# A change to a kernel

A Trainium2 kernel in Tile for eight cores. Each change is traced through the code before it is run; then its result is given, and at the end why.

## The inputs

From the reference program:

~~~python
kernel_name = 'mk_adj_preln_d1_adj_1024_bb4573'
def setup_float32(seed: int = 0):
    np.random.seed(seed)
    _w = jnp.asarray
    def _rec_inputs():
        import jax
        import jax.numpy as jnp
        _gk = jax.random.key(0)
        x = -0.0002928 + 1 * jax.random.normal(jax.random.fold_in(_gk, 1), (2708, 1024), jnp.float32)
        _a = jax.random.bernoulli(jax.random.fold_in(_gk, 2), 0.0014771, (2708, 2708))
        _af = _a.astype(jnp.float32)
        adj = _af
        return x, adj
    x, adj = _rec_inputs()
    def _L0_gnn_setup():
        import jax, jax.numpy as jnp
        import numpy as np
        import math
        SENT_DIM = 1024
        N_SENT = 4096
        key = jax.random.key(0)
        ks = jax.random.split(key, 8)
        D = SENT_DIM
        s = 1.0 / math.sqrt(D)
        return {'sent_embed': jax.random.normal(ks[0], (N_SENT, D), dtype=jnp.float32), 'adj_tensor': jax.random.randint(ks[1], (N_SENT, N_SENT), 0, 2).astype(jnp.float32), 'W_q': jax.random.uniform(ks[2], (D, D), jnp.float32, -s, s), 'b_q': jax.random.uniform(ks[3], (D,), jnp.float32, -s, s), 'W_k': jax.random.uniform(ks[4], (D, D), jnp.float32, -s, s), 'b_k': jax.random.uniform(ks[5], (D,), jnp.float32, -s, s), 'W_v': jax.random.uniform(ks[6], (D, D), jnp.float32, -s, s), 'b_v': jax.random.uniform(ks[7], (D,), jnp.float32, -s, s)}
    _L0_gnn_all = _L0_gnn_setup()
    _L0_gnn_in = {k: v for k, v in _L0_gnn_all.items() if k in ('W_q', 'b_q', 'W_k', 'b_k', 'W_v', 'b_v', )}
    del _L0_gnn_all
    return {
        "x": x,
        "adj": adj,
        "L0_gnn_W_q": _L0_gnn_in["W_q"],
        "L0_gnn_b_q": _L0_gnn_in["b_q"],
        "L0_gnn_W_k": _L0_gnn_in["W_k"],
        "L0_gnn_b_k": _L0_gnn_in["b_k"],
        "L0_gnn_W_v": _L0_gnn_in["W_v"],
        "L0_gnn_b_v": _L0_gnn_in["b_v"],
    }
def setup_inputs():
    return {k: jnp.asarray(v).astype(jnp.bfloat16) for k, v in setup_float32(0).items()}
~~~

## The kernel

This version passes the check below.

~~~python
import contextlib
import functools
import itertools
import concourse.bass as bass
import concourse.tile as tile
from concourse import mybir
from concourse.masks import make_identity
from concourse.replica_groups import CoreAddress, get_dma_mask_from_physical, logical_to_physical_core_id
BF = mybir.dt.bfloat16
F32 = mybir.dt.float32
ACT = mybir.ActivationFunctionType
ALU = mybir.AluOpType
ENG = mybir.EngineType
AX = mybir.AxisListType
N, D, C = 2708, 1024, 8
MA = 272
WL = 256
OL, OX = WL // 8, 128 - WL // 8
PEN = 10000.0
SC = 1.0 / PEN
NI = 84
NB = 22
R2 = N - 8 * NI
DUP = 2048 - R2
LAST = 8 * NI - 128
VOID = 96
NS = 2048 + 8 * NI
GROUPS = [list(range(8))]
CHUNKS = [(i * 512, 512, i * 512) for i in range(4)] + [
    (2048 + DUP, 6 * NI - DUP, 2048), (2048 + 6 * NI, 2 * NI, R2 + 6 * NI)]
def input_shard_spec():
    return {"L0_gnn_W_q": (None, ("core_a", "core_b")), "L0_gnn_W_k": (None, "hbm")}
def kernel(tc, ins, outs):
    nc = tc.nc
    x, adj, out = ins["x"], ins["adj"], outs[0]
    wq, wk, wv = ins["L0_gnn_W_q"], ins["L0_gnn_W_k"], ins["L0_gnn_W_v"]
    bq, bk, bv = ins["L0_gnn_b_q"], ins["L0_gnn_b_k"], ins["L0_gnn_b_v"]
    with (
        tc.sbuf_pool(name="big", bufs=1) as big,
        tc.sbuf_pool(name="mix", bufs=1) as mix,
        tc.sbuf_pool(name="hpool", bufs=1) as hpool,
        tc.psum_pool(name="pz", bufs=1) as pz,
        tc.psum_pool(name="pa", bufs=1) as pa,
        tc.psum_pool(name="pm", bufs=1) as pm,
    ):
        hT_all = hpool.tile([128, 2, 8, 8, 128], BF, name="hT_all", offset=0)
        hT2_x = hpool.tile([128, 8 * NI + 96, 8], BF, name="hT2_x", offset=32768)
        hT2_all = hT2_x[:, 0:8 * NI].rearrange("p (r f) c -> p r f c", r=8)
        V_all = big.tile([128, 2, 8, D], BF, name="V_all")
        V2_all = big.tile([128, 8, 6, 128], BF, name="V2_all")
        V2_own = big.tile([128, 6, 128], BF, name="V2_own")
        WvO = big.tile([128, 8, 128], BF, name="WvO")
        bvo = big.tile([128, 128], BF, name="bvo")
        GT = big.tile([128, 8, 2, 128], BF, name="GT")
        GT2 = big.tile([128, 8, NI], BF, name="GT2")
        adjT = big.tile([128, NB, NI], BF, name="adjT")
        adj_i = big.tile([NI, N], BF, name="adji")
        adj_t = [big.tile([128, N], BF, name="adj0"), None]
        x_t = [big.tile([128, D], BF, name=f"x{t}") for t in range(2)]
        x_i = big.tile([NI, D], BF, name="xi")
        r_t = big.tile([128, 4], F32, name="r_t")
        rbc = big.tile([128, NI], F32, name="rbc")
        ident = big.tile([128, 128], BF, name="ident")
        identf = big.tile([128, 128], F32, name="identf")
        ones = big.tile([128, 128], BF, name="ones")
        eps = big.tile([128, 1], F32, name="eps")
        bqk = big.tile([16, 128], BF, name="bqk")
        bT = big.tile([128, 16], BF, name="bT")
        prod = big.tile([128, 8], F32, name="prod")
        cc = big.tile([128, 1], F32, name="cc")
        chl = big.tile([128, 2], BF, name="chl")
        onesf = big.tile([128, 1], F32, name="onesf")
        sq0 = big.tile([128, 1], F32, name="sq0")
        uw = big.tile([128, 1], F32, name="uw")
        ru = big.tile([128, 4], F32, name="ru")
        dru = big.tile([128, NI], F32, name="dru")
        w32 = big.tile([128, 8], F32, name="w32")
        w32s = big.tile([128, 8], F32, name="w32s")
        early_cm = tc.sbuf_pool(name="early", bufs=1)
        early = early_cm.__enter__()
        M_a = early.tile([128, 8, MA], BF, name="M_a")
        M_b = early.tile([128, 8, 512], BF, name="M_b")
        M_c = early.tile([128, 8, 256], BF, name="M_c")
        WvT = early.tile([128, 8, WL], BF, name="WvT")
        WvX = early.tile([128, 8, 8, OX], BF, name="WvX")
        wvx_own = early.tile([128, 8, OX], BF, name="wvx_own")
        wv_t = [mix.tile([128, D], BF, name=f"wv{e}", offset=2048 * e) for e in range(2)]
        wv_s = early.tile([OX, D], BF, name="wvs")
        bvb = early.tile([128, D], BF, name="bvb")
        hT = [early.tile([128, 8, 128], BF, name=f"hT{t}") for t in range(2)]
        hT_i = early.tile([128, NI, 8], BF, name="hTi")
        wk_t = early.tile([128, 8, 512], BF, name="wk")
        wq_t = early.tile([128, 8, 256], BF, name="wq")
        own_a = early.tile([128, MA], BF, name="own_a")
        own_c = early.tile([128, 256], BF, name="own_c")
        own_b = early.tile([128, 512], BF, name="own_b")
        u_all = early.tile([128, 8, 128], BF, name="u_all")
        own_u = early.tile([128, 128], BF, name="own_u")
        hu = early.tile([128, D], BF, name="hu")
        turn = itertools.count()
        def bank():
            return pz.tile([128, 512], F32, name=f"zp{next(turn) % 5}")
        def bank16():
            return bank()[:].bitcast(BF)
        make_identity(nc, ident[:])
        nc.vector.memset(ones[:], 1.0)
        nc.vector.memset(eps[:], 1e-5)
        nc.vector.memset(onesf[:], 1.0)
        wqr, wkr = wq.rearrange("(k p) m -> p k m", p=128), wk.rearrange("(k p) m -> p k m", p=128)
        def load_wk(k, n=2):
            nc.sync.dma_start(out=wk_t[:, k:k + n], in_=wkr[:, k:k + n])
        def load_wq(k):
            nc.sync.dma_start(out=wq_t[:, k:k + 4], in_=wqr[:, k:k + 4])
        nc.scalar.dma_start(out=bqk[8:16], in_=bk.rearrange("(k p) -> k p", p=128))
        load_wq(0)
        load_wk(0)
        nc.scalar.dma_start(out=bqk[0:8], in_=bq.rearrange("(k p) -> k p", p=128))
        load_wk(2)
        load_wq(4)
        pid = nc.sync.partition_id()
        nc.sync.dma_start(out=x_t[0][:], in_=x[bass.ds(pid * 128, 128), :])
        load_wk(4, 1)
        load_wk(5, 1)
        load_wk(6)
        nc.sync.dma_start(out=x_t[1][:], in_=x[bass.ds(pid * 128 + 1024, 128), :])
        for e in range(2):
            nc.sync.dma_start(out=wv_t[e][:], in_=wv[e * 128:(e + 1) * 128, :])
        nc.sync.dma_start(out=wv_s[:], in_=wv[bass.ds(pid * OX + WL, OX), :])
        nc.sync.dma_start(out=x_i[:], in_=x[bass.ds(pid * NI + R2, NI), :])
        gpid = nc.gpsimd.partition_id()
        gr2i = gpid * NI + R2
        nc.vector.memset(own_a[:], 0.0)
        with contextlib.ExitStack() as stack:
            stack.enter_context(tc.manual_schedule(engines={ENG.PE, ENG.DVE, ENG.Activation, ENG.Pool}))
            shared = [hT_all[:], hT2_all[:], M_a[:], M_c[:], M_b[:], u_all[:], WvX[:]]
            colv_scope = stack.enter_context(contextlib.ExitStack())
            with contextlib.ExitStack() as col_scope:
                col = col_scope.enter_context(tc.collective(replica_groups=GROUPS, shared_outs=shared, sems=8))
                s_h, s_m, s_w = col.sems[0:3], col.sems[3:7], col.sems[7]
                xn, mvs = {}, {}
                sts = {}
                def half_stats(src, n, tag, i):
                    if i == 0:
                        sts[tag] = early.tile([128, 2, 6], F32, name="st" + tag)
                    nc.vector.bn_stats(out=sts[tag][0:n, i, :], in_=src[:, i * 512:(i + 1) * 512])
                def aggregate(n, tag):
                    mvs[tag] = early.tile([128, 2], F32, name="mv" + tag)
                    nc.vector.bn_aggr(out=mvs[tag][0:n], in_=sts[tag][0:n].rearrange("p a b -> p (a b)"))
                def stats(src, n, tag):
                    half_stats(src, n, tag, 0)
                    half_stats(src, n, tag, 1)
                    aggregate(n, tag)
                sds = {}
                def deviation(n, tag):
                    sds[tag] = early.tile([128, 1], F32, name="sd" + tag)
                    nc.scalar.activation(sds[tag][0:n], mvs[tag][0:n, 1:2], ACT.Sqrt, bias=eps[0:n])
                def normalize(src, n, tag):
                    mv = mvs[tag]
                    if tag not in sds:
                        deviation(n, tag)
                    sd = sds[tag]
                    xn[tag] = early.tile([128, D], BF, name="rows", bufs=3)
                    nc.vector.reciprocal(sd[0:n], sd[0:n])
                    nc.vector.tensor_scalar(xn[tag][0:n], src, mv[0:n, 0:1], sd[0:n], ALU.subtract, ALU.mult)
                def h_T(n, tag):
                    tp = bank16().rearrange("p (k f) -> p k f", f=128)
                    for k in range(8):
                        nc.tensor.transpose(tp[:, k, 0:n], xn[tag][0:n, k * 128:(k + 1) * 128], ident[0:n, 0:n])
                    return tp
                def h_keep(dst, n, tp):
                    nc.vector.tensor_relu(dst[:], tp[:, :, 0:n])
                def wv_T(e, between=None):
                    tp = bank16().rearrange("p (k f) -> p k f", f=128)
                    for k in range(8):
                        nc.tensor.transpose(tp[:, k, :], wv_t[e][:, k * 128:(k + 1) * 128], ident[:])
                    es = slice(e * 128, (e + 1) * 128)
                    if between is None:
                        nc.scalar.copy(WvT[:, :, es], tp[:])
                        return
                    nc.scalar.copy(WvT[:, 0:4, es], tp[:, 0:4])
                    between()
                    nc.scalar.copy(WvT[:, 4:8, es], tp[:, 4:8])
                def send_h(t):
                    if t == 2:
                        col.remote_dma_broadcast_einops(
                            hT2_all[:].rearrange("p r f c -> p r (f c)"), hT_i[:].rearrange("p f c -> p (f c)"),
                            remote_sem=s_h[t], repeat="R p f -> S p R f")
                        return
                    col.remote_dma_broadcast_einops(
                        hT_all[:, t].rearrange("p r c f -> p r (c f)"),
                        hT[t][:].rearrange("p c f -> p (c f)"),
                        remote_sem=s_h[t], repeat="R p f -> S p R f")
                V_own = [early.tile([128, D], BF, name=f"vown{t}") for t in range(2)]
                def v_part(t, hf):
                    vp = bank()
                    for k in range(8):
                        nc.tensor.matmul(vp[:, 0:4 * OX], hT[t][:, k, :], WvX[:, 4 * hf:4 * hf + 4, k, :],
                                         start=(k == 0), stop=(k == 7))
                    return vp
                def v_keep(t, c0, c1, r0, r1, vp):
                    n = (r1 - r0) * (c1 - c0)
                    b0 = r0 * OL if c0 == 0 else WL + r0 * OX
                    nc.vector.tensor_tensor(
                        V_own[t][:].rearrange("p (r c) -> p r c", c=128)[:, r0:r1, c0:c1],
                        vp[:, 0:n].rearrange("p (r c) -> p r c", c=c1 - c0),
                        bvb[:, b0:b0 + n].rearrange("p (r c) -> p r c", c=c1 - c0), ALU.add)
                def send_v(t):
                    colv.remote_dma_broadcast_einops(
                        V_all[:, t], V_own[t][:], remote_sem=colv.sems[t], repeat="R p f -> S p R f")
                def warm(n):
                    wp = pm.tile([128, 512], F32, name="misc")
                    for i in range(n):
                        nc.tensor.matmul(wp[:, 0:512], ones[:], ones[:].unsqueeze(1).to_broadcast([128, 4, 128]),
                                         start=True, stop=True)
                nc.scalar.activation(sq0[:], eps[:], ACT.Sqrt)
                warm(8)
                ppid = nc.tensor.partition_id()
                w_col = nc.tensor.snap(ppid // 2 * 128, min_val=0, max_val=384)
                u_col = nc.tensor.snap(ppid % 2 * 128, min_val=0, max_val=128)
                mp = [pa.tile([128, 512], F32, name=f"av{hf}") for hf in range(2)]
                up = pm.tile([128, 512], F32, name="misc")
                def m_part(k):
                    for q in range(2):
                        lhsT = wq_t[:, k, q * 128:(q + 1) * 128]
                        nc.tensor.matmul(mp[q][:], lhsT, wk_t[:, k, :], start=(k == 0), stop=(k == 7))
                def bias():
                    bp = bank16()
                    nc.tensor.transpose(bp[:, 0:16], bqk[:], ident[0:16, 0:16])
                    nc.vector.tensor_copy(bT[:], bp[:, 0:16])
                def uw_part(k):
                    nc.tensor.matmul(up[:, k:k + 1], wk_t[:, k, bass.ds(w_col, 128)], bT[:, k:k + 1],
                                     start=True, stop=True)
                for k in range(3):
                    m_part(k)
                bias()
                m_part(3)
                for k in range(4):
                    uw_part(k)
                for k in range(4, 8):
                    m_part(k)
                for k in range(4, 8):
                    uw_part(k)
                stats(x_t[0][:], 128, "0")
                normalize(x_t[0][:], 128, "0")
                half_stats(x_t[1][:], 128, "1", 0)
                nc.vector.tensor_reduce(uw[:], up[:, 0:8], AX.X, ALU.add)
                nc.vector.tensor_copy(own_a[:, 2:3], uw[:])
                nc.vector.tensor_tensor(own_a[:, 3:4], uw[:], own_a[:, 2:3], ALU.subtract)
                for dst, c0, n in ((own_a[:, 16:MA], 0, 128), (own_c[:], 128, 128), (own_b[:], 256, 256)):
                    for q in range(2):
                        nc.scalar.copy(dst[:, q * n:(q + 1) * n], mp[q][:, c0:c0 + n])
                half_stats(x_t[1][:], 128, "1", 1)
                aggregate(128, "1")
                col.remote_dma_broadcast_einops(M_a[:], own_a[:], remote_sem=s_m[0], repeat="R p f -> S p R f")
                col.remote_dma_broadcast_einops(M_c[:], own_c[:], remote_sem=s_m[1], repeat="R p f -> S p R f")
                col.remote_dma_broadcast_einops(M_b[:], own_b[:], remote_sem=s_m[2], repeat="R p f -> S p R f")
                nc.gpsimd.dma_start(out=bvb[:], in_=bv[:].partition_broadcast(128))
                t0 = h_T(128, "0")
                nc.scalar.activation(hT[0][:, 0:4], t0[:, 0:4], ACT.Relu)
                nc.vector.tensor_relu(hT[0][:, 4:8], t0[:, 4:8])
                wv_T(0, lambda: deviation(128, "1"))
                normalize(x_t[1][:], 128, "1")
                wv_T(1)
                v00, v10 = (pa.tile([128, 512], F32, name=f"av{i}") for i in range(2))
                def v_local(t, vp, c0, c1):
                    for k in range(8):
                        nc.tensor.matmul(vp[:, c0:c1], hT[t][:, k, :], WvT[:, k, c0:c1], start=(k == 0), stop=(k == 7))
                tp = bank16().rearrange("p (k f) -> p k f", f=128)
                for k in range(8):
                    nc.tensor.transpose(tp[:, k, 0:OX], wv_s[:, k * 128:(k + 1) * 128], ident[0:OX, 0:OX])
                nc.scalar.copy(wvx_own[:], tp[:, :, 0:OX])
                ur = bank()
                for k in range(8):
                    nc.tensor.matmul(ur[:, 0:128], bT[:, 8 + k:9 + k].to_broadcast([128, 128]),
                                     wq_t[:, k, bass.ds(u_col, 128)], start=(k == 0), stop=(k == 7))
                v_local(0, v00, 0, 128)
                t1 = h_T(128, "1")
                for ks in (slice(0, 4), slice(4, 8)):
                    nc.vector.tensor_relu(hT[1][:, ks], t1[:, ks])
                nc.vector.tensor_copy(own_u[:], ur[:, 0:128])
                v_local(0, v00, 128, 256)
                stats(x_i[:], NI, "i")
                normalize(x_i[:], NI, "i")
                col.remote_dma_broadcast_einops(
                    WvX[:].rearrange("p r k e -> p r (k e)"), wvx_own[:].rearrange("p k e -> p (k e)"),
                    remote_sem=s_w, repeat="R p f -> S p R f")
                col.remote_dma_broadcast_einops(u_all[:], own_u[:], remote_sem=s_m[3], repeat="R p f -> S p R f")
                send_h(0)
                nc.gpsimd.dma_start(out=adj_t[0][:], in_=adj[bass.ds(gpid * 128, 128), :])
                send_h(1)
                v_local(1, v10, 0, 256)
                for i, M in enumerate((M_a, M_c, M_b)):
                    col.wait_inc(s_m[i], 16, acquire=[M[:]])
                nc.vector.tensor_tensor(w32[:].rearrange("p (h m) -> p m h", h=2),
                                        M_a[:, :, 2].rearrange("p (m h) -> p m h", h=2),
                                        M_a[:, :, 3].rearrange("p (m h) -> p m h", h=2), ALU.add)
                nc.vector.tensor_scalar(w32s[:], w32[:], SC / 32, None, ALU.mult)
                nc.vector.tensor_scalar(w32[:], w32[:], 1.0 / 32, None, ALU.mult)
                nc.vector.tensor_tensor_reduce(
                    prod[:], bT[:, 0:8], bT[:, 8:16], 1.0, 0.0, ALU.mult, ALU.add, accum_out=cc[:])
                nc.vector.tensor_copy(chl[:, 0:1], cc[:])
                nc.vector.tensor_tensor(chl[:, 1:2], cc[:], chl[:, 0:1], ALU.subtract)
                nc.vector.tensor_copy(identf[:], ident[:])
                def M_lhsT(k, m):
                    src, q, j = (k // 2) * 2 + m // 4, k % 2, m % 4
                    if j < 2:
                        return (M_a[:, src, 16:MA], M_c[:, src])[j][:, q * 128:(q + 1) * 128]
                    return M_b[:, src, q * 256 + (j - 2) * 128:q * 256 + (j - 1) * 128]
                for i, m in enumerate((0, 4, 1, 5, 2, 3, 6, 7)):
                    if i == 4:
                        tp_i = h_T(NI, "i")
                        nc.vector.tensor_relu(hT_i[:].rearrange("p f c -> p c f"), tp_i[:, :, 0:NI])
                        send_h(2)
                        nc.gpsimd.dma_start(out=adj_i[:], in_=adj[bass.ds(gr2i, NI), :])
                        adj_t[1] = mix.tile([128, N], BF, name="adj1", offset=0)
                        nc.gpsimd.dma_start(out=adj_t[1][:], in_=adj[bass.ds(gpid * 128 + 1024, 128), :])
                        nc.gpsimd.tensor_copy(WvO[:, :, 0:OL], WvT[:, :, bass.ds(gpid * OL, OL)])
                        nc.gpsimd.tensor_copy(WvO[:, :, OL:128], wvx_own[:])
                        nc.gpsimd.tensor_copy(bvo[:, 0:OL], bvb[:, bass.ds(gpid * OL, OL)])
                        nc.gpsimd.tensor_copy(bvo[:, OL:128], bvb[:, bass.ds(gpid * OX + WL, OX)])
                        col.wait_inc(s_m[3], 16, acquire=[u_all[:]])
                        col.wait_inc(s_w, 16, acquire=[WvX[:]])
                        for t in range(2):
                            col.wait_inc(s_h[t], 16, acquire=[hT_all[:, t]])
                        col.wait_inc(s_h[2], 16, acquire=[hT2_all[:]])
                        col_scope.close()
                        colv = colv_scope.enter_context(tc.collective(
                            replica_groups=GROUPS, shared_outs=[V_all[:], V2_all[:]], sems=3))
                        v_keep(0, 0, OL, 0, 8, v00)
                        v_keep(1, 0, OL, 0, 8, v10)
                        for t, (tag, n) in enumerate((("0", 128), ("1", 128), ("i", NI))):
                            nc.vector.scalar_tensor_tensor(
                                hu[0:n], xn[tag][0:n], 0.0, u_all[0:n].rearrange("p r c -> p (r c)"), ALU.max, ALU.mult,
                                accum_out=ru[0:n, t:t + 1])
                        nc.vector.tensor_scalar(dru[0:NI], identf[0:NI, 0:NI], ru[0:NI, 2:3], None, ALU.mult)
                    gp = bank()
                    for t in range(2):
                        for k in range(8):
                            nc.tensor.matmul(gp[:, t * 128:t * 128 + 128], M_lhsT(k, m), hT[t][:, k, :],
                                             start=(k == 0), stop=(k == 7))
                    nc.scalar.activation(GT[:, m].rearrange("p t f -> p (t f)"), gp[:, 0:256], ACT.Identity,
                                         bias=w32[:, m:m + 1], scale=1.0 / 32)
                    if i == 1:
                        nc.scalar.activation(sq0[:], eps[:], ACT.Exp)
                for g in range(2):
                    gp = bank()
                    for i in range(4):
                        m = g * 4 + i
                        for k in range(8):
                            nc.tensor.matmul(gp[:, i * NI:(i + 1) * NI], M_lhsT(k, m), hT_i[:, :, k],
                                             start=(k == 0), stop=(k == 7))
                    for i in range(4):
                        m = g * 4 + i
                        nc.vector.tensor_scalar(GT2[:, m], gp[:, i * NI:(i + 1) * NI], SC / 32, w32s[:, m:m + 1],
                                                ALU.mult, ALU.add)
                vp = [[v_part(t, hf) for hf in range(2)] for t in range(2)]
                cp = bank()
                for i in range(2):
                    nc.tensor.matmul(cp[:, 0:1], ones[:], chl[:, i:i + 1], start=(i == 0), stop=(i == 1))
                nc.vector.tensor_copy(cc[:], cp[:, 0:1])
                nc.tensor.matmul(cp[:, 128:128 + NI], onesf[0:NI].to_broadcast([NI, 128]), dru[0:NI], start=True, stop=True)
                nc.vector.tensor_scalar(r_t[:, 0:2], ru[:, 0:2], cc[:], 1.0 / 32, ALU.add, ALU.mult)
                nc.vector.tensor_scalar(rbc[:], cp[:, 128:128 + NI], cc[:], SC / 32, ALU.add, ALU.mult)
                for t in range(2):
                    for hf in range(2):
                        v_keep(t, OL, 128, 4 * hf, 4 * hf + 4, vp[t][hf])
                    send_v(t)
            def key_cols(rows, b, c0):
                if b < 16:
                    return rows[:, b * 128:(b + 1) * 128]
                if b == 21 and rows.shape[1] == NS + 96:
                    return rows[:, NS - 32:NS + 96]
                c0 += min((b - 16) * 128, LAST)
                return rows[:, c0:c0 + 128]
            def key_hT(b, k):
                if b < 16:
                    return hT_all[:, b // 8, b % 8, k, :]
                j = min((b - 16) * 128, LAST)
                return hT2_all[:].rearrange("p r f c -> p (r f) c")[:, j:j + 128, k]
            def adj_T(g):
                tp = bank16()
                for i in range(11):
                    b = g * 11 + i
                    nc.tensor.transpose(tp[:, i * NI:(i + 1) * NI], key_cols(adj_i, b, R2), ident[0:NI, 0:NI])
                nc.scalar.copy(adjT[:, g * 11:g * 11 + 11].rearrange("p b i -> p (b i)"), tp[:, 0:11 * NI])
            early_cm.__exit__(None, None, None)
            with tc.sbuf_pool(name="late", bufs=2, reuse_waits="tile") as late:
                state = {}
                class scores:
                    def __init__(self, t):
                        self.t = t
                        self.s = late.tile([128, NS], F32, name="s")
                        self.P = late.tile([128, NS + 96], BF, name=f"P{t}", bufs=1)
                        nc.gpsimd.memset(self.s[:, 2048:2048 + DUP], -1.0e30)
                        self.mx = late.tile([128, 8], F32, name="mx")
                    def chunk(self, ci):
                        t, s, mx = self.t, self.s, self.mx
                        j0, n, key0 = CHUNKS[ci]
                        zp = bank() if (t, ci) != (1, 5) else pa.tile([128, 512], F32, name="av1")
                        if ci < 4:
                            segs = [(0, 512, hT_all[:, ci // 2, ci % 2 * 4:ci % 2 * 4 + 4])]
                        else:
                            r0 = key0 - R2
                            segs = [(0, n, hT2_all[:].rearrange("p r f c -> p c (r f)")[:, :, r0:r0 + n].unsqueeze(1))]
                        for o, w, src in segs:
                            for k in range(8):
                                nc.tensor.matmul(zp[:, o:o + w], GT[:, k, t, :], src[:, :, k, :],
                                                 start=(k == 0), stop=(k == 7))
                        sl = s[:, j0:j0 + n]
                        pen = late.tile([128, 512], BF, name="pen", bufs=3)
                        return [
                            lambda: nc.vector.scalar_tensor_tensor(
                                sl, zp[:, 0:n], r_t[:, t:t + 1], adj_t[t][:, key0:key0 + n], ALU.add, ALU.mult),
                            lambda: nc.vector.tensor_scalar(pen[:, 0:n], sl, 0.0, -PEN, ALU.is_equal, ALU.mult),
                            lambda: nc.vector.tensor_tensor_reduce(
                                sl, sl, pen[:, 0:n], 1.0, -3.0e38, ALU.add, ALU.max, accum_out=mx[:, ci:ci + 1])]
                    def top(self):
                        self.nm = late.tile([128, 1], F32, name="nm")
                        nc.vector.tensor_reduce(self.nm[:], self.mx[:, 0:6], AX.X, ALU.max, negate=True)
                    def exp(self):
                        sm = late.tile([128, 1], F32, name="sm")
                        nc.scalar.activation(self.P[:, 0:NS], self.s[:], ACT.Exp, bias=self.nm[:], accum_out=sm[:])
                        self.sm = sm
                    def invert(self):
                        self.rs = late.tile([128, 1], F32, name="rs")
                        nc.vector.reciprocal(self.rs[:], self.sm[:])
                        nc.vector.tensor_scalar(self.P[:, 0:NS], self.P[:, 0:NS], self.rs[:], None, ALU.mult)
                        nc.scalar.copy(self.P[:, NS:NS + 96].rearrange("p (g j) -> p g j", j=32),
                                       self.P[:, NS - 32:NS].unsqueeze(1).to_broadcast([128, 3, 32]))
                eT = late.tile([128, NB, NI], F32, name="eT", bufs=1)
                PT2 = late.tile([128, NB, NI], BF, name="PT2", bufs=1)
                m1 = late.tile([128, NI], F32, name="m1", bufs=1)
                m4 = late.tile([128, 4, NI], F32, name="m4", bufs=1)
                SMALL = [(0, 6), (6, 6), (12, 6), (18, 4)]
                def small_part(p):
                    b0, nb = SMALL[p]
                    return eT[:, b0:b0 + nb]
                def key_hT2(b, k):
                    if b < 16:
                        return key_hT(b, k)
                    j = min((b - 16) * 128, LAST)
                    return hT2_rows[:, k, j:j + 128]
                def small_scores(p):
                    b0, nb = SMALL[p]
                    zp = bank()
                    for i in range(nb):
                        for k in range(8):
                            nc.tensor.matmul(zp[:, i * NI:(i + 1) * NI], key_hT2(b0 + i, k), GT2[:, k, :],
                                             start=(k == 0), stop=(k == 7))
                    sl = small_part(p)
                    zs = zp[:, 0:nb * NI].rearrange("p (b i) -> p b i", i=NI)
                    row = rbc[:].unsqueeze(1).to_broadcast([128, nb, NI])
                    if p == 0:
                        nc.vector.tensor_tensor(sl, zs, row, ALU.add)
                    else:
                        nc.scalar.copy(sl, zs)
                        nc.gpsimd.tensor_tensor(sl, sl, row, ALU.add)
                def small_mask(p):
                    b0, nb = SMALL[p]
                    sl = small_part(p)
                    nc.vector.tensor_tensor(sl, sl, adjT[:, b0:b0 + nb], ALU.mult)
                def small_pen(p):
                    sl = small_part(p)
                    nc.vector.scalar_tensor_tensor(sl, sl, 0.0, sl, ALU.is_equal, ALU.subtract)
                    if p == 2:
                        nc.vector.memset(eT[0:DUP, 16], 1.0e30)
                    elif p == 3:
                        nc.vector.memset(eT[0:VOID, 21], 1.0e30)
                def small_min(p):
                    b0, nb = SMALL[p]
                    nc.vector.tensor_reduce(m4[:, p], eT[:, b0:b0 + nb].rearrange("p b i -> p i b"), AX.X, ALU.min)
                def small_max():
                    mt = pm.tile([128, 512], F32, name="misc")
                    nc.tensor.transpose(mt[0:NI, 0:128], m1[:], identf[:])
                    nm = late.tile([NI, 1], BF, name="nm2", bufs=1)
                    nc.vector.tensor_reduce(nm[:], mt[0:NI, 0:128], AX.X, ALU.min)
                    dg = late.tile([NI, NI], BF, name="dg", bufs=1)
                    nc.vector.tensor_scalar(dg[:], ident[0:NI, 0:NI], nm[:], None, ALU.mult)
                    return dg
                def small_shift(dg):
                    mb = pm.tile([128, 512], F32, name="misc")
                    nc.tensor.matmul(mb[:, 0:NI], ones[0:NI, :], dg[:], start=True, stop=True)
                    mbs = late.tile([128, NI], F32, name="mbs", bufs=1)
                    nc.scalar.copy(mbs[:], mb[:, 0:NI])
                    nc.gpsimd.tensor_tensor(eT[:], eT[:], mbs[:].unsqueeze(1).to_broadcast([128, NB, NI]), ALU.subtract)
                def small_exp():
                    nc.scalar.activation(PT2[:], eT[:], ACT.Exp, scale=-PEN)
                def small_sum():
                    nc.vector.tensor_reduce(m1[:], PT2[:].rearrange("p b i -> p i b"), AX.X, ALU.add)
                def value_block(b, r):
                    if b < 16:
                        return V_all[:, b // 8, b % 8, r * 128:(r + 1) * 128]
                    return V2_all[:, r, b - 16]
                def value_columns(b, c0, n, ps=slice(0, 128)):
                    if c0 < WL:
                        rs, cs = slice(c0 // OL, (c0 + n) // OL), slice(0, OL)
                    else:
                        rs, cs = slice((c0 - WL) // OX, (c0 - WL + n) // OX), slice(OL, 128)
                    if b < 16:
                        return V_all[:, b // 8, b % 8].rearrange("p (r c) -> p r c", c=128)[:, rs, cs]
                    return V2_all[ps, rs, b - 16, cs]
                def transposed(sc, g):
                    if g == 0:
                        sc.PT = late.tile([128, NB, 128], BF, name="PT")
                    nb = 8 if g < 2 else 6
                    tp = bank16().rearrange("p (k f) -> p k f", f=128)
                    for i in range(nb):
                        b = g * 8 + i
                        nc.tensor.transpose(tp[:, i, :], key_cols(sc.P, b, 2048), ident[:])
                    if g < 2:
                        nc.scalar.copy(sc.PT[:, g * 8:g * 8 + 8], tp[:])
                    else:
                        nc.vector.tensor_copy(sc.PT[:, 16:22], tp[:, 0:6])
                def deliver(col, sems, o, rcv, own, own0, rest, cuts):
                    for arm in tc.SwitchCoreId([ENG.Pool, ENG.SP], n=128):
                        rank = arm.logical % 8
                        root = logical_to_physical_core_id(arm.logical - rank, 0)
                        dst = CoreAddress.from_physical(root)
                        if rank == 0:
                            total = 0
                            for r in range(1, 8):
                                src = logical_to_physical_core_id(arm.logical + r, 0)
                                total += get_dma_mask_from_physical(src, root).bit_count()
                            if sems[0] == 0:
                                col.wait_entry_barrier(synchronizes=[rcv[:]])
                            nc.sync.dma_start(out=own, in_=o[own0:])
                            for sem, (p0, p1) in zip(sems, cuts):
                                col.wait_inc(col.sems[sem], total, acquire=[rcv[p0:p1]])
                                nc.sync.dma_start(out=rest[p0:p1], in_=rcv[p0:p1])
                        else:
                            for sem, (p0, p1) in zip(sems, cuts):
                                col.remote_dma(
                                    rcv[p0:p1, rank - 1], o[p0:p1], remote_sem=col.sems[sem], pid=dst.pnc,
                                    routing_id=dst.rid, dma_engine_mask=get_dma_mask_from_physical(arm.pa.phys, root))
                def weigh(sc, c0, n, aps, start, stop, between={}):
                    w = n // len(aps)
                    for i, ap in enumerate(aps):
                        for b in range(NB - 1):
                            nc.tensor.matmul(ap[:, 0:w], sc.PT[:, b, :], value_columns(b, c0 + i * w, w),
                                             start=(start and b == 0), stop=(stop and b == NB - 2))
                            if b in between:
                                between[b]()
                        if stop:
                            finish(sc, c0, n, aps, i)
                outs_t = {}
                def finish(sc, c0, n, aps, i):
                    t, w = sc.t, n // len(aps)
                    if i == 0:
                        outs_t[t, c0] = late.tile([128, n], BF, name=f"o{t}_{c0}", bufs=1)
                    nc.vector.scalar_tensor_tensor(outs_t[t, c0][:, i * w:(i + 1) * w], aps[i][:, 0:w], 0.0,
                                                   x_t[t][:, c0 + i * w:c0 + (i + 1) * w], ALU.max, ALU.add)
                def send_out(sc, c0, n, rcv, col, sems, cuts=((0, 128),)):
                    r0, sl = 1024 * sc.t, slice(c0, c0 + n)
                    deliver(col, sems, outs_t[sc.t, c0], rcv, out[r0:r0 + 128, sl], 0,
                            out[r0 + 128:r0 + 1024, sl].rearrange("(r p) f -> p r f", p=128), cuts)
                def small_attend(between):
                    oT = late.tile([128, 8, NI], BF, name="oT", bufs=1)
                    small_sum()
                    for hf in range(2):
                        ap = bank()
                        for i in range(4):
                            m = hf * 4 + i
                            for b in range(NB):
                                nc.tensor.matmul(ap[:, i * NI:(i + 1) * NI], value_block(b, m),
                                                 PT2[:, b, :], start=(b == 0), stop=(b == NB - 1))
                            if (hf, i) in between:
                                between[hf, i]()
                        nc.scalar.copy(oT[:, hf * 4:hf * 4 + 4].rearrange("p m i -> p (m i)"), ap[:, 0:4 * NI])
                    sp = pm.tile([128, 512], F32, name="misc")
                    nc.tensor.matmul(sp[0:NI, 0:1], m1[:], onesf[:], start=True, stop=True)
                    rs = late.tile([NI, 1], F32, name="rs2", bufs=1)
                    nc.vector.reciprocal(rs[:], sp[0:NI, 0:1])
                    return rs, oT
                o2 = late.tile([NI, D], BF, name="o2", bufs=1)
                def small_out(rs, oT):
                    tp = pm.tile([128, 512], F32, name="misc")[:].bitcast(BF)
                    for m in range(8):
                        nc.tensor.transpose(tp[0:NI, m * 128:(m + 1) * 128], oT[:, m, :], ident[:])
                    rl = late.tile([NI, D], BF, name="rl2", bufs=1)
                    for sl, cs in ((slice(WL, D), slice(OL, 128)), (slice(0, WL), slice(0, OL))):
                        nc.scalar.activation(rl[:, sl].rearrange("p (r c) -> p r c", r=8),
                                             tp[0:NI].rearrange("p (r c) -> p r c", c=128)[:, :, cs],
                                             ACT.Relu, scale=rs[:])
                        nc.vector.tensor_tensor(o2[:, sl], rl[:, sl], x_i[:, sl], ALU.add)
                def small_send(col, sem, rcv):
                    deliver(col, [sem], o2, rcv, out[2048:R2 + NI, :], DUP,
                            out[R2 + NI:N, :].rearrange("(r p) f -> p r f", p=NI), [(0, NI)])
                def value_hT(j, k):
                    j = min(j * 128, 8 * NI - 32)
                    return hT2_x[:, j:j + 128, k]
                def v2_sums(vp, j0, nj):
                    for j in range(nj):
                        for k in range(8):
                            nc.tensor.matmul(vp[:, j * 128:(j + 1) * 128], value_hT(j0 + j, k), WvO[:, k, :],
                                             start=(k == 0), stop=(k == 7))
                    nc.vector.tensor_tensor(
                        V2_own[:, j0:j0 + nj], vp[:, 0:nj * 128].rearrange("p (j c) -> p j c", c=128),
                        bvo[:].unsqueeze(1).to_broadcast([128, nj, 128]), ALU.add)
                hT2_rows = late.tile([128, 8, 8 * NI], BF, name="hT2_rows", bufs=1)
                sc0 = scores(0)
                for g in range(3):
                    j = 8 * NI + 32 * g
                    nc.scalar.copy(hT2_x[:, j:j + 32], hT2_x[:, 8 * NI - 32:8 * NI])
                for k in range(0, 8, 2):
                    (nc.gpsimd.tensor_copy if k < 4 else nc.scalar.copy)(
                        hT2_rows[:, k:k + 2], hT2_all[:].rearrange("p r f c -> p c (r f)")[:, k:k + 2])
                for ci in range(6):
                    for step in sc0.chunk(ci):
                        step()
                    if ci == 3:
                        v2_sums(bank(), 0, 4)
                        v2_sums(bank(), 4, 2)
                        colv.remote_dma_broadcast_einops(
                            V2_all[:].rearrange("p r j c -> p r (j c)"), V2_own[:].rearrange("p j c -> p (j c)"),
                            remote_sem=colv.sems[2], repeat="R p f -> S p R f")
                        for t in range(2):
                            colv.wait_inc(colv.sems[t], 16, acquire=[V_all[:, t]])
                        colv.wait_inc(colv.sems[2], 16, acquire=[V2_all[:]])
                        colv_scope.close()
                    if ci == 4:
                        adj_T(0)
                sc1 = scores(1)
                adj_T(1)
                sc0.top()
                for p in range(4):
                    small_scores(p)
                    small_mask(p)
                    if p > 0:
                        small_min(p - 1)
                    small_pen(p)
                small_min(3)
                sc0.exp()
                nc.vector.tensor_reduce(m1[:], m4[:].rearrange("p b i -> p i b"), AX.X, ALU.min)
                c = [sc1.chunk(0), sc1.chunk(1)]
                sc0.invert()
                c[0][0]()
                c[1][0]()
                c[0][1]()
                c.append(sc1.chunk(2))
                dg = small_max()
                c[1][1]()
                c[0][2]()
                c[2][0]()
                c[1][2]()
                c.append(sc1.chunk(3))
                transposed(sc0, 0)
                small_shift(dg)
                for i in range(3, 6):
                    if i > 3:
                        c.append(sc1.chunk(i))
                    c[i - 1][1]()
                    c[i][0]()
                    c[i - 1][2]()
                    if i < 5:
                        transposed(sc0, i - 2)
                c[5][1]()
                c[5][2]()
                sc1.top()
                small_exp()
                sc1.exp()
                hw = 4 * OX
                pieces = [(0, WL, hw), (0, WL + hw, hw), (0, 0, WL),
                          (1, WL, 5 * OX), (1, WL + 5 * OX, 3 * OX), (1, 0, WL)]
                offs = [14 * sum(n for _, _, n in pieces[:i]) for i in range(6)]
                rcv = [hpool.tile([128, 7, n], BF, name=f"rcv{i}", offset=offs[i])
                       for i, (_, _, n) in enumerate(pieces)]
                rcv2 = hpool.tile([NI, 7, D], BF, name="rcv_s", offset=28672)
                shared2 = [r[:] for r in rcv] + [rcv2[:]]
                with tc.collective(replica_groups=GROUPS, shared_outs=shared2, sems=8) as col2:
                    def at(i):
                        t, c0, n = pieces[i]
                        return (sc0, sc1)[t], c0, n
                    av = [[pa.tile([128, 512], F32, name=f"av{i}")] for i in range(2)]
                    weigh(*at(0), av[0], True, False)
                    sc1.invert()
                    rs2, oT = small_attend({(1, g): functools.partial(transposed, sc1, g) for g in range(3)})
                    def side_by_side():
                        av.extend([[bank()] for _ in range(3)])
                        av.append([bank(), bank()])
                        for i, g, j in ((0, 0, 0), (1, 1, 0), (2, 2, 0), (3, 3, 0),
                                        (5, 0, 0), (5, 1, 1), (4, 2, 0)):
                            sc, c0, n = at(i)
                            w = n // len(av[i])
                            ps = slice(32 * g, 32 * g + 32)
                            nc.tensor.matmul(av[i][j][:, 0:w], sc.PT[ps, 21, :], value_columns(21, c0 + j * w, w, ps),
                                             start=(i > 1), stop=(i == 0))
                        finish(*at(0), av[0], 0)
                        send_out(*at(0), rcv[0], col2, [0])
                        small_send(col2, 1, rcv2)
                    steps = {1: lambda: small_out(rs2, oT), 4: side_by_side}
                    weigh(*at(1), av[1], True, True, steps)
                    send_out(*at(1), rcv[1], col2, [2])
                    for i in range(2, 5):
                        weigh(*at(i), av[i], False, True)
                        send_out(*at(i), rcv[i], col2, [1 + i])
                    weigh(*at(5), av[5], False, True)
                    send_out(*at(5), rcv[5], col2, [6, 7], ((0, 64), (64, 128)))
~~~

## The check

Each version is built for the chip and then run in the instruction-level simulator with its race detector on. The run must end, and the outputs must be finite and agree with the reference within bounds. A version can fail by a data race, a semaphore race, a deadlock, NaN or inf, wrong values, a read of memory that it has not written, or a refusal by the build. The simulator fills memory that was never written with NaN and refuses most reads of bytes that still belong to an earlier tile. Tile gives a tile its slot at its first write; tiles of one tag take their slots in the order in which the code first writes them, while other ready work may be reordered; a deadlock over slots is found when the kernel is built.

## Change 1, to the kernel above

~~~diff
--- before.py
+++ after.py
@@ -255,6 +255,10 @@
                 col.remote_dma_broadcast_einops(M_c[:], own_c[:], remote_sem=s_m[1], repeat="R p f -> S p R f")
                 col.remote_dma_broadcast_einops(M_b[:], own_b[:], remote_sem=s_m[2], repeat="R p f -> S p R f")
                 nc.gpsimd.dma_start(out=bvb[:], in_=bv[:].partition_broadcast(128))
+                ur = bank()
+                for k in range(8):
+                    nc.tensor.matmul(ur[:, 0:128], bT[:, 8 + k:9 + k].to_broadcast([128, 128]),
+                                     wq_t[:, k, bass.ds(u_col, 128)], start=(k == 0), stop=(k == 7))
                 t0 = h_T(128, "0")
                 nc.scalar.activation(hT[0][:, 0:4], t0[:, 0:4], ACT.Relu)
                 nc.vector.tensor_relu(hT[0][:, 4:8], t0[:, 4:8])
@@ -269,10 +273,6 @@
                 for k in range(8):
                     nc.tensor.transpose(tp[:, k, 0:OX], wv_s[:, k * 128:(k + 1) * 128], ident[0:OX, 0:OX])
                 nc.scalar.copy(wvx_own[:], tp[:, :, 0:OX])
-                ur = bank()
-                for k in range(8):
-                    nc.tensor.matmul(ur[:, 0:128], bT[:, 8 + k:9 + k].to_broadcast([128, 128]),
-                                     wq_t[:, k, bass.ds(u_col, 128)], start=(k == 0), stop=(k == 7))
                 v_local(0, v00, 0, 128)
                 t1 = h_T(128, "1")
                 for ks in (slice(0, 4), slice(4, 8)):
@@ -286,8 +286,9 @@
                     remote_sem=s_w, repeat="R p f -> S p R f")
                 col.remote_dma_broadcast_einops(u_all[:], own_u[:], remote_sem=s_m[3], repeat="R p f -> S p R f")
                 send_h(0)
-                nc.gpsimd.dma_start(out=adj_t[0][:], in_=adj[bass.ds(gpid * 128, 128), :])
+                nc.gpsimd.dma_start(out=adj_t[0][:, 0:1024], in_=adj[bass.ds(gpid * 128, 128), 0:1024])
                 send_h(1)
+                nc.gpsimd.dma_start(out=adj_t[0][:, 1024:N], in_=adj[bass.ds(gpid * 128, 128), 1024:N])
                 v_local(1, v10, 0, 256)
                 for i, M in enumerate((M_a, M_c, M_b)):
                     col.wait_inc(s_m[i], 16, acquire=[M[:]])
@@ -353,12 +354,14 @@
                         m = g * 4 + i
                         nc.vector.tensor_scalar(GT2[:, m], gp[:, i * NI:(i + 1) * NI], SC / 32, w32s[:, m:m + 1],
                                                 ALU.mult, ALU.add)
-                vp = [[v_part(t, hf) for hf in range(2)] for t in range(2)]
+                vp = [[v_part(0, 0)]]
                 cp = bank()
                 for i in range(2):
                     nc.tensor.matmul(cp[:, 0:1], ones[:], chl[:, i:i + 1], start=(i == 0), stop=(i == 1))
+                nc.tensor.matmul(cp[:, 128:128 + NI], onesf[0:NI].to_broadcast([NI, 128]), dru[0:NI], start=True, stop=True)
                 nc.vector.tensor_copy(cc[:], cp[:, 0:1])
-                nc.tensor.matmul(cp[:, 128:128 + NI], onesf[0:NI].to_broadcast([NI, 128]), dru[0:NI], start=True, stop=True)
+                vp[0].append(v_part(0, 1))
+                vp.append([v_part(1, hf) for hf in range(2)])
                 nc.vector.tensor_scalar(r_t[:, 0:2], ru[:, 0:2], cc[:], 1.0 / 32, ALU.add, ALU.mult)
                 nc.vector.tensor_scalar(rbc[:], cp[:, 128:128 + NI], cc[:], SC / 32, ALU.add, ALU.mult)
                 for t in range(2):
~~~

### Trace

1. Hunks in order.
 - Hunk 1 adds `ur = bank()` and eight matmuls into `ur[:, 0:128]` ahead of `t0 = h_T(128, "0")`. It touches tags `zp*`, `bT`, `wq_t`, `u_col`.
 - Hunk 2 deletes that block from its place after the `wv_s` transposes. The reader `nc.vector.tensor_copy(own_u[:], ur[:, 0:128])` does not move.
 - Hunk 3 splits the `adj_t[0]` load into columns 0:1024 and 1024:N, the second after `send_h(1)`.
 - Hunk 4 places `cp` after the first `v_part`, puts the `dru` matmul before the `cc` copy, and issues the other three `v_part` calls after that copy. `vp` keeps its 2 by 2 shape.

2. Hunk 1, operands. Are all the bytes written first? `bT` gets all 16 columns in `bias()` by `nc.vector.tensor_copy(bT[:], bp[:, 0:16])`. `wq_t` is filled by `load_wq(0)` and `load_wq(4)`, and `m_part` has already read all eight k. `u_col` is snapped above, under `up`. The operands are the ones the block had before. Nothing is unwritten.

3. Hunks 1 and 2, bank numbers. `bank()` names its tile `f"zp{next(turn) % 5}"`, and the pool is `pz` with `bufs=1`, so each name has one slot. Uses of `turn` before this section: `warm`, `up` and `mp` come from `pm` and `pa` and take no turn.
 Before the change: `bp` turn 0 (zp0), `t0` 1 (zp1), `wv_T(0)` 2 (zp2), `wv_T(1)` 3 (zp3), `wv_s` tp 4 (zp4), `ur` 5 (zp0), `t1` 6 (zp1).
 After: `bp` 0 (zp0), `ur` 1 (zp1), `t0` 2 (zp2), `wv_T(0)` 3 (zp3), `wv_T(1)` 4 (zp4), `wv_s` tp 5 (zp0), `t1` 6 (zp1).
 So `ur` and `t1` now share zp1, where before they did not.

4. Is `ur` finished before `t1` is first written? The code order around `t1` is: `t1 = h_T(128, "1")` (PE transposes into zp1), then `nc.vector.tensor_relu(hT[1][:, ks], t1[:, ks])` twice, then `nc.vector.tensor_copy(own_u[:], ur[:, 0:128])`. The last access of `ur` is that copy, so the slot is released only after it. The first transpose into `t1` therefore waits for the `own_u` copy.

5. Could the copy run ahead of the relus? The section is under `tc.manual_schedule(engines={ENG.PE, ENG.DVE, ENG.Activation, ENG.Pool})`, so VectorE issues in the order written, and the Trainium skill's PSUM page calls its queue strict FIFO. The `own_u` copy stands behind both relus. The relus read `t1` and wait for its transposes. The chain closes: `t1` transposes wait for the release of `ur`; that waits for the copy; the copy is queued behind the relus; the relus wait for the `t1` transposes.

6. Could another slot break the cycle? `bufs=1` gives zp1 no second slot, and the other four names are separate tags. Eight banks are already used: five zp, two av, one misc. No other instruction releases `ur`. The cycle does not depend on data or timing and holds on every core.

7. Other early tiles. `wv_s` tp takes zp0 after `bp`, whose last reader is the `bT` copy far above. `t0` takes fresh zp2. Those neighbours carry no similar wait.

8. Hunk 3. Are all columns of `adj_t[0]` still loaded? 0:1024 and 1024:2708 meet without gap or overlap, and source and destination slices have equal widths. Readers slice `adj_t[t][:, key0:key0 + n]`, and each depends, through Tile's tracking, on the write of the columns it reads. The split is harmless.

9. Hunk 4, banks. Later turns: `gp` 7 to 10, `tp_i` 11, `gp` 12 to 15, the two `GT2` groups 16 and 17. Then `v_part(0, 0)` 18 (zp3), `cp` 19 (zp4), `v_part(0, 1)` 20 (zp0), `v_part(1, 0)` 21 (zp1), `v_part(1, 1)` 22 (zp2): five different names, so no tile waits for one read later here.

10. Hunk 4, flags in `cp`. Does `start=True` on the `dru` matmul spoil column 0 before the `cc` copy? The column 0 pair has already stopped, and the PSUM page says the first-matmul flag clears bits over the bank, not data. `cp[:, 0:1]` keeps its sum. `dru` is written earlier, in the `i == 4` block, and `cc` is copied before both of its `tensor_scalar` readers. This part holds.

11. Weighing. The split load and the `cp` reorder stand. The moved `ur` shifts the five-bank rotation so that `t1` needs the bank that `ur` holds, while the reader freeing it sits behind readers of `t1` on an in-order engine. That is certain on every schedule, and a cycle over slots is found when the kernel is built. The forecast is a deadlock.

Verdict before the run: it deadlocks (chance of passing: 3 in 100).

### Result

The version deadlocked.

~~~text
concourse.bass_interp.DeadlockException: Deadlock detected!
Tile zp1_339 (needed by I-340, InstMatmult from kernel.py::168) is waiting for a slot of tag 'zp1' (without tag= or offset=, a tile's tag is its name) of pool 'pz' (bufs=1); all of that tag's slots are held by zp1_273.
If the tiles on a line above must be live at the same time, raise bufs= for their tag or give some of them another tag.
Core 0, ins I-341, InstMatmult from kernel.py::168 deadlocked waiting for instruction I-340, InstMatmult from kernel.py::168 to start in instruction I-341
Core 0, ins I-342, InstMatmult from kernel.py::168 deadlocked waiting for instruction I-340, InstMatmult from kernel.py::168 to start in instruction I-342
Core 0, ins I-344, InstMatmult from kernel.py::168 deadlocked waiting for instruction I-340, InstMatmult from kernels/tile_own_f
~~~

## Trying a fix

Steps 4 and 5 found it: `zp1_339` is `t1`, `zp1_273` is `ur`, and I-340 is the first transpose into `t1`. A repair must put the `own_u` copy ahead of the `t1` relus on VectorE; placing it before `h_T(128, "1")` keeps the early `ur`.

~~~diff
--- before.py
+++ after.py
@@ -275,8 +275,8 @@
                 nc.scalar.copy(wvx_own[:], tp[:, :, 0:OX])
                 v_local(0, v00, 0, 128)
+                nc.vector.tensor_copy(own_u[:], ur[:, 0:128])
                 t1 = h_T(128, "1")
                 for ks in (slice(0, 4), slice(4, 8)):
                     nc.vector.tensor_relu(hT[1][:, ks], t1[:, ks])
-                nc.vector.tensor_copy(own_u[:], ur[:, 0:128])
                 v_local(0, v00, 128, 256)
                 stats(x_i[:], NI, "i")
~~~

The copy now waits only for the eight `ur` matmuls, which stand before every transpose of `t0` and `t1` on TensorE. It releases zp1, the transposes run, and the relus follow, so no wait points backward. No tile or turn is added. The remaining risk is a fault in the split load or the `cp` reorder that the deadlock hid; turns 18 to 22 use five names, and later reuse waits only on reads already queued. Chance of passing: 93 in 100.

The patched version passed the check.

The run confirms that the earlier copy lets the build order the kernel and that the outputs pass; it was not run on a chip. The patch cures the fault and keeps every hunk. It leaves a wait that the passing kernel does not have: the `t1` transposes wait for the `own_u` copy. "must put" is too strong: all eight banks are taken, but `ur` could use the `misc` bank of `pm`, since `up` is read before `ur` is written and the next `misc` tile is made in `small_max`. "waits only for" omits `normalize(x_t[1][:], 128, "1")`, ahead on VectorE.

## Why change 1 failed

A one-slot tag passes to its next tile only after all accesses of the earlier tile, so the earlier tile's last reader may not stand, on an in-order engine, behind a reader of the next. The single slot comes from `bufs=1`; the release is how Tile frees a tile.

In the passing kernel the same relus and copy were safe because `ur` was turn 5 (zp0), and `t1`, turn 6 (zp1), followed `t0`, whose readers come earlier.

On a chip. The build stops while the instructions are being ordered, so no program exists and nothing reaches a chip.

The trace in hindsight. Steps 3, 4 and 5 decide the verdict and hold. Step 2 misplaces one line: `u_col` is snapped before `up` is made, not under it; nothing rests on that. Step 5 took the issue order from the name `tc.manual_schedule` and the printed engine list; the deadlock agrees with that reading. The split `adj_t[0]` load and the reordered `cp` block could not be run in the failing version; the patched version keeps both and passed, which tests them only together.

To carry over. When a tile taken from a rotating set of one-slot names is moved earlier, recount the turns of every tile after it. Then check, for each two successive tiles of one name, that no access of the later tile, nor anything that waits for one, stands ahead of a remaining access of the earlier tile on the same in-order engine.
